# A change to a kernel

A Trainium2 kernel in raw Bass. Each change is traced through the code before it is run; then its result is given, and at the end why.

## The inputs

From the reference program:

~~~python
kernel_name = 'mk_cond_resid_d2_seqx_r4_93dc9a'
~~~

The reference program's inputs, by name, type and shape:

~~~text
x: float32 [16, 256, 256]
cond_256: float32 [16, 64]
mask_SxS_bk1: bool [256, 256]
L0_cond_Wq: float32 [256, 256]
L0_cond_Wk: float32 [256, 256]
L0_cond_Wv: float32 [256, 256]
L0_cond_Wo: float32 [256, 256]
L0_cond_g1w: float32 [256, 64]
L0_cond_g1b: float32 [256]
L0_cond_b1w: float32 [256, 64]
L0_cond_b1b: float32 [256]
L0_cond_g2w: float32 [256, 64]
L0_cond_g2b: float32 [256]
L0_cond_b2w: float32 [256, 64]
L0_cond_b2b: float32 [256]
L0_cond_gate_w: float32 [1024, 256]
L0_cond_hid_w: float32 [1024, 256]
L0_cond_out_w: float32 [256, 1024]
L1_cond_Wq: float32 [256, 256]
L1_cond_Wk: float32 [256, 256]
L1_cond_Wv: float32 [256, 256]
L1_cond_Wo: float32 [256, 256]
L1_cond_rms_scale: float32 [256]
L1_cond_Wc: float32 [512, 64]
L1_cond_bc: float32 [512]
~~~

## The kernel

This version passes the check below. Parts that the changes do not touch are left out, as marked.

~~~python
from contextlib import ExitStack
import concourse.bass as bass
from concourse import mybir
F32 = mybir.dt.float32
F32R = mybir.dt.float32r
BF16 = mybir.dt.bfloat16
I32 = mybir.dt.int32
U8 = mybir.dt.uint8
ACT = mybir.ActivationFunctionType
ALU = mybir.AluOpType
AX_X = mybir.AxisListType.X
P = 128
B = 16
T = 256
D = 256
H = 16
DH = D // H
HID = 1024
FC = D // P
TC = T // P
HC = HID // P
DT = 64
EPS = 1e-6
SCORE_SCALE = DH ** -0.5
PARTS = 6 * DH
MASKED = PARTS + 1
ROWS = MASKED + 3
# ... lines 28 to 30 left out
VW = 32
NEG = -1.0e38
VAR_TOP = 3.0e38
# ... lines 34 to 37 left out
FIRST, LAST = -3, 2 * B + 1
SPARE = B + 3
C_G1, C_B1, C_G2, C_B2, C_SHIFT, C_SCALE = 0, 2, 4, 6, 8, 10
CCH = 12
def stages(s):
    def layer(n):
        return None if n < 0 or n >= 2 * B else n // B
    at = {"N": s + 3, "A": s + 2, "V": s + 1, "B1": s + 1, "B2": s, "C": s - 1}
    found = {k: layer(n) for k, n in at.items()}
    found["C2"] = 0 if layer(s - 2) == 0 else None
    found["C3"] = 0 if layer(s - 3) == 0 else None
    found["R"] = 1 if layer(s - 2) == 1 else None
# ... lines 50 to 59 stand in the diff
        if g == 0 and L["A"] == 1:
            uses.append("Q")
        if g == 1 and L["C"] is not None:
            uses += ["T1a", "T1b"]
        if g == 1 and L["B2"] is not None:
            uses.append("sh1")
        if g == 1 and L["A"] == 0:
            uses.append("Q")
        if g == 2 and L["C"] is not None:
            uses.append("T2")
        if g == 3 and L["C"] is not None:
# ... lines 71 to 92 stand in the diff
    USES_BEFORE[_s + 1] = tuple(n + len(u) for n, u in zip(USES_BEFORE[_s], turns_of(_s)))
class Step:
    def __init__(self, s0, turn=None, full=True):
        self.s0, self.turn, self.full = s0, turn, full
        self.par = s0 % 2
        self.L = stages(s0)
        self.s = s0 if turn is None else turn * 2 + s0
    def n(self, ahead):
        return self.s + ahead
    def last(self):
        return Step(self.s0 - 1, self.turn, self.full)
    def bank(self, use):
        in_turn, small = turns_of(self.s0)
        spare = use in small
        at, banks = (small, 1) if spare else (in_turn, 2)
        k = USES_BEFORE[self.s0][spare] + at.index(use)
        before = k // banks
        if self.turn is not None:
            per = (USES_BEFORE[self.s0 + 2][spare] - USES_BEFORE[self.s0][spare]) // banks
            before = self.turn * per + before
        if spare:
            return 2, before
        return k % 2, before
# ... lines 116 to 119 left out
def after(eng, sem, count):
    if isinstance(count, int) and count <= 0:
        return
    eng.wait_ge(sem, count)
def run_steps(eng, step, short=None):
# ... lines 125 to 131 left out
    def layer_1(full):
# ... lines 133 to 137 left out
        for s in range(29, LAST + 1):
            step(Step(s, full=full))
    if short is None:
        layer_1(True)
    else:
        with eng.If(short() == 1):
# ... lines 144 to 150 stand in the diff
            return ctx.enter_context(nc.sbuf_tensor(name, shape, dt))
        def pb(name):
            return ctx.enter_context(nc.psum_tensor(name, [P, 512], F32))
        def sem(name):
            return ctx.enter_context(nc.semaphore(name))
        X = sb("X", [P, B, FC, T], F32)
# ... lines 157 to 167 left out
        nrm = sb("nrm", [P, FC, T], F32)
        xnh = [sb(f"xnh{i}", [P, FC, T], F32R) for i in range(2)]
        xnl = [sb(f"xnl{i}", [P, FC, T], F32R) for i in range(2)]
        dg = sb("dg", [P, 4, P], F32)
        crm = sb("crm", [P, FC, T], F32)
# ... lines 173 to 178 left out
        on = sb("on", [P, TC, H, DH], F32)
# ... lines 180 to 188 left out
        ident = sb("ident", [P, P], F32)
        identb = sb("identb", [P, P], BF16)
        ones = sb("ones", [P, P], F32)
        mean1 = sb("mean1", [P, 1], F32)
        cond = sb("cond", [P, CCH, B], F32)
# ... lines 194 to 199 stand in the diff
        nparts = sb("nparts", [P, TC, 3, 8], BF16)
        rows = sb("rows", [P, T], BF16)
        nT = rows[0:24, :]
        mask_row = rows[32:33, :]
        rsum = sb("rsum", [P, TC, H], F32)
# ... lines 205 to 212 left out
        s1ps = [pb(f"s1ps{i}") for i in range(2)]
        s2ps = [pb(f"s2ps{i}") for i in range(2)]
# ... lines 215 to 220 stand in the diff
        small_loaded = sem("small_loaded")
        raw_hi = sem("raw_hi")
# ... lines 223 to 227 left out
        stack_ones = sem("stack_ones")
# ... lines 229 to 232 left out
        cond_ready = sem("cond_ready")
# ... lines 234 to 238 left out
        sq_n = sem("sq_n")
        sq_c = sem("sq_c")
        z_ready = sem("z_ready")
# ... lines 242 to 248 stand in the diff
        c_affine = sem("c_affine")
        c_hi = sem("c_hi")
# ... lines 251 to 267 left out
        RAW = [
# ... lines 269 to 279 left out
        def flat(ap):
            return ap.rearrange("p a b -> p (a b)")
        block = ctx.enter_context(nc.Block())
        @block.sync
        def _(sp):
            def load_x(n):
                sp.dma_start(X[:, bass.ds(n, 1), :, :].rearrange("p o c t -> p (o c) t"),
                             xT[:, :, bass.ds(n * T, T)].rearrange("c p t -> p c t")).then_inc(x_loaded, 16)
            def load_raw(i):
                src = RAW[i][0]
                if i >= 2:
# ... lines 291 to 296 stand in the diff
            for i, buf in enumerate((y, rest, crm)):
                sp.dma_start(flat(buf[0:DT, :, :]), cond_w[:, 512 * i:512 * (i + 1)]).then_inc(small_loaded, 16)
            load_raw(0)
            for i, src in enumerate((mask, maskT)):
                sp.dma_start(hf[:, i, 0:P].bitcast(I32).rearrange("p (c t) -> p c t", c=TC), src)\
# ... lines 302 to 304 left out
            def write_parts(par, row, parts, written):
                for c in range(FC):
                    dst = bass.AP(scr[par].tensor, (6 * DH * c + row) * 8 * T,
                                  [[T, P], [DH * 8 * T, 3], [1, T]])
                    sp.dma_start(dst, parts[:, :, c, :]).then_inc(written, 16)
            def read_stack(par, half_):
                row = 0
                for parts in (3, 2, 1):
                    k = DH * parts
                    src = bass.AP(scr[par].tensor, half_ * 6 * DH * 8 * T,
                                  [[8 * T, k], [(6 * DH - k) * 8 * T, 2], [1, 8 * T]])
                    dst = stack[par][row:row + k, :, 8 * half_:8 * half_ + 8, :]
                    sp.dma_start(dst.rearrange("r o h t -> r o (h t)"), src).then_inc(stack_loaded[half_], 16)
# ... lines 318 to 322 left out
            def mask_row_in(st, half_):
                if st.s0 in (BRANCH - 1, BRANCH):
                    sp.wait_ge(mask_row_ready, 1)
                    sp.dma_start(kst[st.par][PARTS:MASKED, 8 * half_:8 * half_ + 8, :],
                                 mask_row[:, None, :].to_broadcast([1, 8, T])).then_inc(mask_row_loaded[half_], 16)
            def step(st):
                L, par = st.L, st.par
                registers = []
                def held(count):
                    if isinstance(count, int):
                        return count
                    registers.append(nc.sync.alloc_register(f"held{st.s0}_{len(registers)}"))
                    nc.sync.reg_mov(registers[-1], count)
# ... lines 336 to 341 stand in the diff
                heads_used = [held(UNITS * n_b2 + 8), held(UNITS * n_b2 + 16)]
                rows_used = [held(UNITS * n_b2), held(UNITS * (n_b2 - 1))]
# ... lines 344 to 348 left out
                result_made = held(st.n(-2 - B) + 1)
                def rows_in(half_):
                    after(sp, s2_full, rows_used[half_])
                    after(sp, *rows_made[half_])
# ... lines 353 to 358 stand in the diff
                        after(sp, swap_lo, m)
                        if m == 0:
                            sp.wait_ge(n_lo, B)
                            sp.wait_ge(n_hi, B)
                        sp.dma_start(nrm[:, :, :], w1[m].rearrange("(c p) n -> p c n", p=P)).then_inc(swap_loaded, 16)
                if L["N"] == 0 and st.s0 > FIRST:
                    after(sp, x_loaded, x_before)
                    load_x(n_x)
                if st.s0 == FIRST + 1:
                    load_raw(3)
# ... lines 369 to 374 stand in the diff
                    after(sp, q_low, a_split)
                    write_parts(par, 0, qp, q_written)
                    after(sp, k_low, a_split)
                    write_parts(par, 3 * DH, kp, k_written)
                    after(sp, q_written, a_written)
                    after(sp, k_written, a_written)
                    if L["B2"] is not None:
                        after(sp, s2_full, heads_used[0])
# ... lines 383 to 392 stand in the diff
                    mask_row_in(st, 1)
                    read_stack(par, 1)
# ... lines 395 to 397 left out
            sp.wait_ge(out_stored, 16 * B)
        @block.tensor
        def _(pe):
            mm = nc.tensor.matmul
# ... lines 402 to 407 left out
            for c in range(CCH):
                src = (y, rest, crm)[c // 4][0:DT, :, :].rearrange("p a b -> p (a b)")
                last = mm(acc[:, B * c:B * (c + 1)], src[:, P * (c % 4):P * (c % 4 + 1)],
                          cT[:, 0 if c < 8 else 1, :], start=True, stop=True)
            last.then_inc(cond_mm, 1)
            def open_bank(st, use):
                b, k = st.bank(use)
                after(pe, work_free[b], k)
                return work[b], work_full[b]
            def project_T(out, w, xh, xl, chunks=FC):
                for m in range(FC):
                    for c in range(chunks):
                        last = mm3(out[:, m * T:(m + 1) * T], Wh[:, w, c, P * m:P * (m + 1)],
# ... lines 421 to 511 left out
            def divide_in(st):
                after(pe, oT_ready, 2 * st.n(-1) + 2)
                for qh, use in enumerate(("T1a", "T1b")):
                    bank, full = open_bank(st, use)
                    for j in range(4):
                        last = nc.tensor.transpose(bank[:, P * j:P * (j + 1)], oT[:, j, P * qh:P * (qh + 1)],
                                                   ident[:, :])
                    last.then_inc(full, 1)
            def divide_out(st):
# ... lines 521 to 524 left out
                bank, full = open_bank(st, "T2")
                for m in range(FC):
                    for qh in range(TC):
                        src = on[:, qh, 8 * m:8 * m + 8, :].rearrange("p h d -> p (h d)")
                        last = nc.tensor.transpose(bank[:, T * m + P * qh:T * m + P * (qh + 1)], src,
                                                   ident[:, :])
                last.then_inc(full, 1)
            def value_projection(st):
# ... lines 533 to 535 left out
                bank, full = open_bank(st, "V")
                for t in range(TC):
                    for c in range(FC):
                        last = mm3(bank[:, D * t:D * (t + 1)], xnh[par][:, c, P * t:P * (t + 1)],
                                   xnl[par][:, c, P * t:P * (t + 1)], Wh[:, 2, c, :], Wl[:, 2, c, :],
                                   c == 0, c == FC - 1)
                last.then_inc(full, 1)
            def output_projection(st):
                b, k = st.bank("T2")
                after(pe, work_free[b], k + 1)
                bank, full = open_bank(st, "Wo")
                project_T(bank, 3, oh, ol).then_inc(full, 1)
            def qk_projection(st, use, w):
                after(pe, n_lo, st.n(2) + 1)
                bank, full = open_bank(st, use)
# ... lines 551 to 574 stand in the diff
                out = bank[0:24, 0:P].bitcast(BF16)
                for qh in range(TC):
                    last = nc.tensor.transpose(out[:, P * qh:P * (qh + 1)],
                                               nparts[:, qh, :, :].rearrange("p r h -> p (r h)"), identb[:, :])
                last.then_inc(full, 1)
            def count_hidden():
                pe.wait_ge(counts_in, 1)
                pe.wait_ge(cond_ready, 2)
                for qh in range(TC):
                    last = mm(acc[:, 0:T], ones[:, :], th[:, qh, :], start=qh == 0, stop=qh == TC - 1)
                last.then_inc(counts_ready, 1)
# ... lines 586 to 589 left out
            def step(st):
# ... lines 591 to 596 left out
                if st.s0 == 0:
                    pe.wait_ge(stack_ones, 6)
# ... lines 599 to 602 left out
                if st.s0 == SPARE:
                    pe.wait_ge(x1_ready, B)
                for g in range(SLOTS):
                    if L["C"] is not None:
                        if g == 1:
# ... lines 608 to 614 stand in the diff
                            shift_transpose(st, 0)
                    if g == 0 and L["A"] == 1:
                        query_projection(st)
                    if g == 0 and L["C"] is not None:
# ... lines 619 to 629 left out
                    if g == 3 and L["C"] is not None:
                        if st.s0 - 1 == B:
                            pe.wait_ge(swap_lo, 4)
                        output_projection(st)
                    if g == 1 and L["A"] == 0:
# ... lines 635 to 642 stand in the diff
                        value_projection(st)
                    if L["C2"] is not None:
                        swiglu_up(st, g)
                        if g >= 2:
# ... lines 647 to 657 stand in the diff
            run_steps(nc.tensor, step, short)
        @block.vector
        def _(dve):
            v = nc.vector
            def raw_low(i):
                _, hi, lo = RAW[i]
                dve.wait_ge(raw_loaded[i % 2], 16 * (i // 2 + 1))
                dve.wait_ge(raw_hi, i + 1)
                v.tensor_tensor(lo, flat(raw[i % 2]), hi.bitcast(F32), ALU.subtract).then_inc(raw_lo, 1)
            dve.wait_ge(cond_tanh, 1)
            v.tensor_scalar(cth[:, :], cth[:, :], 0.5, 0.5, ALU.mult, ALU.add).then_inc(setup, 1)
            dve.wait_ge(setup, 1)
            v.tensor_tensor(cT[:, 1, :], cth[:, :], cT[:, 0, :], ALU.mult).then_inc(cond_silu, 1)
            raw_low(0)
            def conditioning():
                dve.wait_ge(cond_mm, 1)
                v.tensor_tensor(cond[:, :, :], acc[:, 0:CCH * B].rearrange("p (c b) -> p c b", c=CCH),
                                cb[:, :][:, :, None].to_broadcast([P, CCH, B]), ALU.add).then_inc(setup, 1)
                dve.wait_ge(setup, 2)
                for c in range(FC):
                    v.tensor_scalar(cond[:, C_SCALE + c, :], cond[:, C_SCALE + c, :], 1.0,
                                    rs[:, c:c + 1], ALU.add, ALU.mult).then_inc(cond_ready, 1)
            def masks_and_path():
                dve.wait_ge(mask_loaded, 32)
                raw_mask, raw_maskT = (hf[:, i, 0:P].bitcast(U8).rearrange("p (c t) -> p c t", c=TC) for i in range(2))
                v.tensor_scalar(th[:, :, :], raw_mask, 1.0, None, ALU.mult).then_inc(counts_in, 1)
                v.tensor_scalar(msk[:, :, :], raw_mask, NEG, None, ALU.mult).then_inc(masks_ready, 1)
                v.tensor_scalar(mskT[:, :, :], raw_maskT, NEG, None, ALU.mult).then_inc(masks_ready, 1)
# ... lines 686 to 720 left out
            def opened(st, use):
                b, k = st.bank(use)
                after(dve, work_full[b], k + 1)
                return work[b], work_free[b]
            def divide(st):
                for qh, use in enumerate(("T1a", "T1b")):
                    bank, free = opened(st, use)
# ... lines 728 to 730 left out
                    v.tensor_tensor(on[:, qh, :, :], heads[:, :, 0:DH],
                                    rsum[:, qh, :][:, :, None].to_broadcast([P, H, DH]), ALU.mult)\
                     .then_inc(free, 1)
            def o_split(st):
                bank, free = opened(st, "T2")
                after(dve, o_high, st.n(-1) + 1)
                v.tensor_tensor(flat(ol[:, :, :]), bank[:, :], flat(oh[:, :, :]).bitcast(F32), ALU.subtract)\
                 .then_inc(free, 1)
            def qk_split(st, use, parts, hi_at, high):
                n = st.n(2)
                bank, free = opened(st, use)
                after(dve, high, n + 1)
                after(dve, k_low if use == "Q" else q_low, n if use == "Q" else n + 1)
                v.tensor_tensor(flat(rest[:, :, :]), bank[:, :],
                                parts[:, hi_at, :, :].rearrange("p c t -> p (c t)"), ALU.subtract).then_inc(free, 1)
            def attention_residual(st):
                n = st.n(-1)
                bank, free = opened(st, "Wo")
                after(dve, z_ready, n)
# ... lines 750 to 773 stand in the diff
                after(dve, tanh_ready, HC * n + i + 1)
                v.scalar_tensor_tensor(th[:, i % 2, :], th[:, i % 2, :], 1.0, bank[:, 0:T],
                                       ALU.add, ALU.mult).then_inc(silu_ready, 1)
                after(dve, silu_ready, HC * n + i + 1)
                after(dve, h_low, HC * n + i - 1)
                v.scalar_tensor_tensor(hf[:, i % 2, :], th[:, i % 2, :], 0.5, bank[:, T:2 * T],
                                       ALU.mult, ALU.mult).then_inc(free, 1)
            def step(st):
# ... lines 782 to 784 left out
                for g in range(SLOTS):
                    if g == 1 and L["C"] is not None:
                        divide(st)
                    if g == 2:
                        if L["C3"] is not None:
                            n = st.n(-3)
                            after(dve, down_done, HC * (n + 1))
                            x_n = X[:, bass.ds(n, 1), :, :].rearrange("p o c t -> p (o c t)")
                            v.tensor_tensor(x_n, acc[:, :], x_n, ALU.add).then_inc(x1_ready, 1)
                        if L["C"] is not None:
# ... lines 795 to 810 stand in the diff
                        maxima(st, g)
                        if g in (3, 7):
                            clamp_maxima(st, g // 4)
                    if g == 1 and L["A"] == 0:
                        qk_split(st, "Q", qp, 0, q_high)
                    if g == 3 and L["C"] == 0:
# ... lines 817 to 824 stand in the diff
                    if m is not None:
                        dve.wait_ge(swap_hi, m + 1)
                        v.tensor_tensor(Wl[:, m, :, :], nrm[:, :, :], Wh[:, m, :, :].bitcast(F32),
# ... lines 828 to 839 left out
        def _(act):
            a = nc.scalar
            def raw_high(i):
                act.wait_ge(raw_loaded[i % 2], 16 * (i // 2 + 1))
                a.copy(RAW[i][1], flat(raw[i % 2])).then_inc(raw_hi, 1)
            act.wait_ge(small_loaded, 16 * 6)
            a.activation(cth[:, :], cT[:, 0, :], ACT.Tanh, scale=0.5).then_inc(cond_tanh, 1)
            raw_high(0)
            def opened(st, use):
                b, k = st.bank(use)
                after(act, work_full[b], k + 1)
                return work[b], work_free[b]
            def exps(st, g):
                n = st.n(0)
                short = st.L["B2"] == 1 and not st.full
                for kh in key_halves(st.L["B2"], st.full):
# ... lines 856 to 861 left out
                    a.activation(E[:, exp_slot(st.L["B2"], st.full, g, kh), :], s2ps[g % 2 if short else u % 2][:, :], ACT.Exp,
                                 scale=SCORE_SCALE).then_inc(exp_done, 2 if short else 1)
# ... lines 864 to 872 left out
            def tanh(st, i):
# ... lines 874 to 877 left out
                a.activation(th[:, i % 2, :], bank[:, 0:T], ACT.Tanh, scale=0.5).then_inc(tanh_ready, 1)
# ... lines 879 to 883 left out
            def affine(st, buf, gain, shift, b, done, count):
                for c in range(FC):
                    a.activation(buf[:, c, :], buf[:, c, :], ACT.Identity,
                                 scale=cond[:, gain + c, bass.ds(b, 1)],
                                 bias=cond[:, shift + c, bass.ds(b, 1)]).then_inc(done, 1)
                after(act, done, count)
            def shift_store(st, half_):
                bank, free = opened(st, f"sh{half_}")
                after(act, shift_loaded[1 - half_], 48 * (st.n(0) + half_))
                a.copy(nT, bank[0:24, 0:P].bitcast(BF16)).then_inc(free, 1)
# ... lines 894 to 897 left out
            def middle(st, use, parts, mid):
                b, k = st.bank(use)
                after(act, work_free[b], k + 1)
# ... lines 901 to 908 stand in the diff
                    if g == 0 and L["C3"] is not None:
                        h_high_part(st.last(), st.n(-3), HC - 1)
                    if g == 2 and L["C"] is not None:
                        bank, _ = opened(st, "T2")
                        a.copy(flat(oh[:, :, :]), bank[:, :]).then_inc(o_high, 1)
# ... lines 914 to 920 left out
                    if g == 6 and st.s0 >= SPARE:
                        if L["B1"] is not None:
# ... lines 923 to 930 stand in the diff
                        exps(st, g)
                        if g == 1:
                            shift_store(st, 1)
                    if g == 5 and st.s0 < SPARE:
# ... lines 935 to 940 left out
                    if g == q_slot(L, 1):
                        bank, _ = opened(st, "K")
                        after(act, k_written, 32 * st.n(2))
# ... lines 944 to 957 stand in the diff
                    if g == 3 and L["V"] is not None:
                        bank, free = opened(st, "V")
# ... lines 960 to 965 stand in the diff
                        a.copy(xnh[1 - st.par][:, :, :],
                               X[:, bass.ds(n - B, 1), :, :].rearrange("p o c t -> p (o c) t")).then_inc(n_hi, 1)
                    if L["C2"] is not None:
                        tanh(st, g)
                        if g >= 1:
# ... lines 971 to 978 stand in the diff
                    if m is not None:
                        act.wait_ge(swap_loaded, 16 * (m + 1))
                        b, k = st.bank(("K", "K", "V", "Wo")[m])
                        act.wait_ge(work_full[b], k + 1)
                        a.copy(Wh[:, m, :, :], nrm[:, :, :]).then_inc(swap_hi, 1)
# ... lines 984 to 994 left out
        def _(pool):
            p = nc.gpsimd
            p.memset(ident[:, :], 0.0).then_inc(consts, 1)
# ... lines 998 to 1001 left out
            for i in range(2):
                last = p.memset(vaug[i][:, :, :, DH:VW], 0.0)
            last.then_inc(consts, 1)
# ... lines 1005 to 1008 left out
            p.tensor_copy(identb[:, :], ident[:, :]).then_inc(consts, 1)
            for i in range(2):
                last = p.memset(vaug[i][:, :, :, DH:DH + 1], 1.0)
            last.then_inc(consts, 1)
            def xb(n):
                return X[:, bass.ds(n, 1), :, :].rearrange("p o c t -> p (o c) t")
            def stack_constants(i):
                p.memset(kst[i][PARTS:ROWS, :, :].bitcast(F32), ONE_PAIR).then_inc(stack_ones, 1)
                p.memset(qst[i][PARTS:MASKED, :, :].bitcast(F32), ONE_PAIR).then_inc(stack_ones, 1)
                pool.wait_ge(stack_ones, 3 * i + 1)
                p.memset(kst[i][PARTS:MASKED, :, :].bitcast(F32), 0.0).then_inc(stack_ones, 1)
# ... lines 1020 to 1024 left out
            def shift_split(st, half_):
# ... lines 1026 to 1034 left out
                p.tensor_tensor(nparts[:, :, 0, :], nm, one, ALU.mult).then_inc(shift_order, 1)
# ... lines 1036 to 1038 left out
                p.tensor_tensor(nparts[:, :, 1, :], nrest[:, :, :], one, ALU.mult).then_inc(shift_order, 1)
                after(pool, shift_order, done + 3)
# ... lines 1041 to 1068 stand in the diff
                        n = st.n(-2)
                        after(pool, c_affine, 2 * (n + 1))
                        p.tensor_tensor(crm[:, :, :], crm[:, :, :], xb(n - B), ALU.add).then_inc(out_ready, 1)
# ... lines 1072 to 1080 stand in the diff
                        shift_split(st, 0)
                    if g == 4 and L["N"] == 1:
                        n = st.n(3)
                        after(pool, n_hi, n + 1)
                        if L["V"] is not None:
                            b, k = st.bank("V")
# ... lines 1087 to 1093 stand in the diff
                            n = st.n(-1)
                            p.tensor_tensor(xb(n), xb(n), y[:, :, :], ALU.add).then_inc(z_ready, 1)
                    if g == 7 and L["C"] == 0:
# ... lines 1097 to 1102 left out
                    shift_split(st, 1)
                if L["N"] == 0:
# ... lines 1105 to 1110 stand in the diff
                p.tensor_tensor(hl[:, i % 2, :], hf[:, i % 2, :], hh[:, i % 2, :].bitcast(F32),
                                ALU.subtract).then_inc(h_low, 1)
            run_steps(nc.gpsimd, step)
def kernel(**inputs):
# ... lines 1115 to 1120 left out
    def by_dim(name):
        return t(name).reshape(D, FC, H // FC, DH).transpose(0, 1, 3, 2).reshape(D, D)
    def chunks(vec):
        return vec.reshape(-1, P).T
    def words(m):
# ... lines 1126 to 1131 stand in the diff
        "w1": np.stack([by_dim("L1_cond_Wq"), by_dim("L1_cond_Wk"), t("L1_cond_Wv"), t("L1_cond_Wo")]),
        "condT": t("cond_256"),
        "cond_w": np.concatenate([t("L0_cond_g1w"), t("L0_cond_b1w"), t("L0_cond_g2w"), t("L0_cond_b2w"),
# ... lines 1135 to 1143 left out
    args = [nc.dram_tensor(k, v.shape, mybir.dt.from_np(v.dtype), kind="ExternalInput").ap()
            for k, v in arrays.items()]
    args.append(nc.dram_tensor("yT", (FC, P, B * T), F32, kind="ExternalOutput").ap())
# ... lines 1147 to 1150 left out
~~~

## The check

Each version is built for the chip and then run in the instruction-level simulator with its race detector on. The run must end, and the outputs must be finite and agree with the reference within bounds. A version can fail by a data race, a semaphore race, a deadlock, NaN or inf, wrong values, a read of memory that it has not written, or a refusal by the build. The simulator fills memory that was never written with NaN and refuses most reads of bytes that still belong to an earlier tile.

## Change 1, to the kernel above

~~~diff
--- before.py
+++ after.py
@@ -50,10 +50,12 @@
     return found
 def q_slot(L, later=0):
     return None if L["A"] is None else 1 - L["A"] + later
-def ms_slot(L):
+def norm_slot(L):
     if L["N"] == 0 or L["C"] == 0:
-        return 5
+        return 4
     return None if L["C"] is None else 6
+def norm_columns(L):
+    return 0 if L["N"] == 0 else 2, 4 if L["C"] is not None else 2
 def bank_uses(L):
     uses = []
     for g in range(SLOTS):
@@ -71,22 +73,18 @@
             uses.append("Wo")
         if g == q_slot(L, 1):
             uses.append("K")
-        if g == 1 and L["R"] is not None:
-            uses.append("bcR")
         if g == 3 and L["V"] is not None:
             uses.append("V")
-        if g == ms_slot(L):
+        if g == norm_slot(L) and L["C"] is not None:
             uses.append("ms")
         if g == 5 and L["B1"] is not None:
             uses.append("sh0")
         if L["C2"] is not None:
             uses.append(f"F{g}")
-        if g == 6:
-            uses += ["bcC"] * (L["C"] == 0) + ["bcN"] * (L["N"] == 0)
     return uses
 def turns_of(s):
     uses = bank_uses(stages(s))
-    small = [u for u in uses if s >= SPARE and u in ("sh0", "sh1", "bcR")]
+    small = [u for u in uses if s >= SPARE and u in ("sh0", "sh1")]
     return [u for u in uses if u not in small], small
 USES_BEFORE = {FIRST: (0, 0)}
 for _s in range(FIRST, LAST + 1):
@@ -144,7 +142,7 @@
             layer_1(False)
         with eng.Else():
             layer_1(True)
-def build(nc, xT, w0, w_ffn, w_out, w1, condT, cond_w, cond_b, rms_scale, mask, maskT, yT):
+def build(nc, xT, x_rows, w0, w_ffn, w_out, w1, condT, cond_w, cond_b, rms_scale, mask, maskT, yT):
     ctx = ExitStack()
     with ctx:
         def sb(name, shape, dt):
@@ -194,6 +192,7 @@
         var = sb("var", [P, 4], F32)
         power = sb("power", [P, 4], F32)
         rstd = sb("rstd", [P, 4], F32)
+        sums = sb("sums", [P, TC], F32)
         nmax = sb("nmax", [P, 2, TC, 8], F32)
         units = sb("units", [P, 8], F32)
         nrest = sb("nrest", [P, TC, 8], F32)
@@ -215,6 +214,7 @@
         pvps = pb("pvps")
         acc = pb("acc")
         work = [pb("work0"), pb("work1"), acc]
+        r_scr = nc.dram_tensor("r_scr", (P, 4), F32, kind="Internal").ap()
         scr = [nc.dram_tensor(f"scr{i}", (2, 6 * DH, 8 * T), BF16, kind="Internal").ap() for i in range(2)]
         x_loaded = sem("x_loaded")
         raw_loaded = [sem(f"raw_loaded{i}") for i in range(2)]
@@ -242,7 +242,10 @@
         work_full = [sem(f"work_full{i}") for i in range(3)]
         work_free = [sem(f"work_free{i}") for i in range(3)]
         rstd_ready = sem("rstd_ready")
-        diag_ready = sem("diag_ready")
+        rows_loaded, sums_ready = sem("rows_loaded"), sem("sums_ready")
+        var_ready = sem("var_ready")
+        rstd_written, rstd_spread = sem("rstd_written"), sem("rstd_spread")
+        n_normed, c_normed = sem("n_normed"), sem("c_normed")
         n_affine = sem("n_affine")
         n_hi = sem("n_hi")
         n_lo = sem("n_lo")
@@ -291,6 +294,9 @@
                     after(sp, raw_lo, i - 1)
                 sp.dma_start(raw[i % 2].rearrange("p a b -> p (a b)").rearrange(
                     "p (c n) -> p c n", c=src.shape[1]), src).then_inc(raw_loaded[i % 2], 16)
+            def load_rows(n):
+                sp.dma_start(flat(nrm[:, :, :]), x_rows[:, bass.ds(n * TC * D, TC * D)]).then_inc(rows_loaded, 16)
+            load_rows(0)
             load_x(0)
             for dst, s in ((cT[:, 0, :], condT), (cb[:, :], cond_b), (rs[:, :], rms_scale)):
                 sp.dma_start(dst, s).then_inc(small_loaded, 16)
@@ -336,6 +342,8 @@
                     return nc.sync.snap(registers[-1], min_val=0, max_val=1 << 20)
                 n_x, n_a, n_b1, n_b2 = st.n(3), st.n(2), st.n(1), st.n(0)
                 x_before = held(16 * n_x)
+                split_before = held(n_x)
+                spread_before, roots_made, roots_written = held(16 * n_x), held(n_x + 1), held(16 * (n_x + 1))
                 scratch_read = held(48 * (n_a - 1))
                 a_split = held(n_a + 1)
                 a_written = held(32 * (n_a + 1))
@@ -353,6 +361,15 @@
                     for r in range(3):
                         sp.dma_start(qst[par if half_ else 1 - par][MASKED + r:MASKED + r + 1, 8 * half_:8 * half_ + 8, :],
                                      rows[8 * r:8 * r + 8, :]).then_inc(shift_loaded[half_], 16)
+                def spread_roots():
+                    c0, c1 = norm_columns(L)
+                    after(sp, rstd_spread, spread_before)
+                    after(sp, rstd_ready, roots_made)
+                    k = c1 - c0
+                    sp.dma_start(bass.AP(r_scr.tensor, 0, [[k, P], [1, k]]), rstd[:, c0:c1]).then_inc(rstd_written, 16)
+                    after(sp, rstd_written, roots_written)
+                    sp.dma_start(flat(dg[:, c0:c1, :]),
+                                 bass.AP(r_scr.tensor, 0, [[0, P], [1, k * P]])).then_inc(rstd_spread, 16)
                 def load_swap(slot):
                     m = SWAPS.get((st.s0, slot))
                     if m is not None:
@@ -369,6 +386,9 @@
                 load_swap(4)
                 if L["B2"] is not None:
                     rows_in(1)
+                if L["N"] == 0 and st.s0 > FIRST:
+                    after(sp, n_lo, split_before)
+                    load_rows(n_x)
                 if L["A"] is not None:
                     for half_ in range(2):
                         after(sp, stack_loaded[half_], scratch_read)
@@ -383,10 +403,14 @@
                     mask_row_in(st, 0)
                     read_stack(par, 0)
                 load_swap(6)
+                if norm_slot(L) == 4:
+                    spread_roots()
                 if L["R"] is not None:
                     store_result(st.n(-2 - B), result_made)
                 if L["B1"] is not None:
                     rows_in(0)
+                if norm_slot(L) == 6:
+                    spread_roots()
                 if L["A"] is not None:
                     if L["B2"] is not None:
                         after(sp, s2_full, heads_used[1])
@@ -551,24 +575,13 @@
                 project_T(bank, w, xnh[st.par], xnl[st.par]).then_inc(full, 1)
             def mean_squares(st):
                 bank, full = open_bank(st, "ms")
-                jobs = []
-                if st.L["N"] == 0:
-                    after(pe, sq_n, st.n(3) + 1)
-                    jobs.append((nrm[:, :, :], 0))
-                if st.L["C"] is not None:
-                    after(pe, sq_c, st.n(-1) + 1)
-                    jobs.append((dg[:, :, :].rearrange("p (c u) t -> p c (u t)", c=FC), 2))
-                for src, col in jobs:
-                    for t in range(TC):
-                        for c in range(FC):
-                            last = mm(bank[:, col + t:col + t + 1], src[:, c, P * t:P * (t + 1)],
-                                      mean1[:, :], start=c == 0, stop=c == FC - 1, skip_group_check=True)
+                after(pe, sq_c, st.n(-1) + 1)
+                src = dg[:, :, :].rearrange("p (c u) t -> p c (u t)", c=FC)
+                for t in range(TC):
+                    for c in range(FC):
+                        last = mm(bank[:, t:t + 1], src[:, c, P * t:P * (t + 1)],
+                                  mean1[:, :], start=c == 0, stop=c == FC - 1, skip_group_check=True)
                 last.then_inc(full, 1)
-            def broadcast_rstd(st, use, col):
-                bank, full = open_bank(st, use)
-                after(pe, diag_ready, st.n(2 if use == "bcR" else 3) + 1)
-                mm(bank[:, 0:T], ones[:, :], dg[:, col:col + 2, :].rearrange("p a b -> p (a b)"),
-                   start=True, stop=True).then_inc(full, 1)
             def shift_transpose(st, half_):
                 bank, full = open_bank(st, f"sh{half_}")
                 after(pe, shift_parts, 2 * st.n(1 - half_) + half_ + 1)
@@ -608,7 +621,7 @@
                             divide_in(st)
                         if g == 2:
                             divide_out(st)
-                    if g == ms_slot(L):
+                    if g == norm_slot(L) and L["C"] is not None:
                         mean_squares(st)
                     if g == 5:
                         if L["B1"] is not None and st.s0 < SPARE:
@@ -635,8 +648,6 @@
                         query_projection(st)
                     if g == q_slot(L, 1):
                         qk_projection(st, "K", 1)
-                    if g == 1 and L["R"] is not None:
-                        broadcast_rstd(st, "bcR", 2)
                     if g == 3 and L["V"] is not None:
                         if st.s0 + 1 == B:
                             pe.wait_ge(swap_lo, 3)
@@ -647,11 +658,6 @@
                             swiglu_down(st.n(-2), g - 2)
                     if g < 2 and L["C3"] is not None:
                         swiglu_down(st.n(-3), HC - 2 + g)
-                    if g == 6:
-                        if L["C"] == 0:
-                            broadcast_rstd(st, "bcC", 2)
-                        if L["N"] == 0:
-                            broadcast_rstd(st, "bcN", 0)
             def short():
                 pe.wait_ge(flag_ready, 1)
                 return nc.tensor.value_load(short_flag[0:1, 0:1], min_val=0, max_val=1)
@@ -750,24 +756,30 @@
                 v.tensor_tensor(flat(y[:, :, :]), bank[:, :],
                                 X[:, bass.ds(n, 1), :, :].rearrange("p o c t -> p (o c t)"), ALU.add)\
                  .then_inc(free, 1)
-            def rsqrt(st):
-                lo = 0 if st.L["N"] == 0 else 2
-                hi = 4 if st.L["C"] is not None else 2
-                c = slice(lo, hi)
-                bank, free = opened(st, "ms")
-                v.tensor_scalar(var[:, c], bank[:, c], EPS, VAR_TOP, ALU.add, ALU.min).then_inc(free, 1)
-            def diagonals(st):
-                lo = 0 if st.L["N"] == 0 else 2
-                hi = 4 if st.L["C"] is not None else 2
-                c = slice(lo, hi)
-                after(dve, rstd_ready, st.n(3) + 1)
-                v.tensor_tensor(dg[:, c, :], ident[:, :][:, None, :].to_broadcast([P, hi - lo, P]),
-                                rstd[:, c][:, :, None].to_broadcast([P, hi - lo, P]), ALU.mult)\
-                 .then_inc(diag_ready, 1)
-            def normalize(st, use, dst, src):
-                bank, free = opened(st, use)
-                v.tensor_tensor(dst, src, bank[:, 0:T][:, None, :].to_broadcast([P, FC, T]), ALU.mult)\
-                 .then_inc(free, 1)
+            def variances(st):
+                if st.L["N"] == 0:
+                    n = st.n(3)
+                    after(dve, sq_n, n + 1)
+                    v.tensor_reduce(sums[:, :], nrm[:, :, :], AX_X, ALU.add).then_inc(sums_ready, 1)
+                    after(dve, sums_ready, n + 1)
+                    v.tensor_scalar(var[:, 0:2], sums[:, :], EPS, VAR_TOP, ALU.add, ALU.min).then_inc(var_ready, 1)
+                if st.L["C"] is not None:
+                    bank, free = opened(st, "ms")
+                    v.tensor_scalar(var[:, 2:4], bank[:, 0:2], EPS, VAR_TOP, ALU.add, ALU.min).then_inc(free, 1)
+            def spread(made, col):
+                c0, c1 = norm_columns(made.L)
+                after(dve, rstd_spread, 16 * (made.n(3) + 1))
+                by_row = flat(dg[:, c0:c1, :]).rearrange("q (p c) -> q c p", c=c1 - c0)
+                return by_row[:, col - c0:col - c0 + 2, :][:, None, :, :].to_broadcast([P, FC, TC, P])
+            def halves(buf):
+                return buf.rearrange("p c (t q) -> p c t q", t=TC)
+            def normalize_c(made):
+                v.tensor_tensor(halves(crm[:, :, :]), halves(y[:, :, :]), spread(made, 2), ALU.mult).then_inc(c_normed, 1)
+            def normalize_n(st):
+                after(dve, x_loaded, 16 * (st.n(3) + 1))
+                v.tensor_tensor(halves(nrm[:, :, :]),
+                                X[:, bass.ds(st.n(3), 1), :, :].rearrange("p o c (t q) -> p (o c) t q", t=TC),
+                                spread(st, 0), ALU.mult).then_inc(n_normed, 1)
             def swiglu(st, i):
                 n = st.n(-2)
                 bank, free = opened(st, f"F{i}")
@@ -795,16 +807,14 @@
                             o_split(st)
                         if L["R"] is not None:
                             after(dve, out_stored, 16 * (st.n(-2) - B))
-                            normalize(st, "bcR", crm[:, :, :], y[:, :, :])
-                    if g == ms_slot(L):
-                        rsqrt(st)
+                            normalize_c(st.last())
+                    if g == norm_slot(L):
+                        variances(st)
                     if g == 7:
                         if L["C"] == 0:
-                            normalize(st, "bcC", crm[:, :, :], y[:, :, :])
+                            normalize_c(st)
                         if L["N"] == 0:
-                            n = st.n(3)
-                            normalize(st, "bcN", nrm[:, :, :],
-                                      X[:, bass.ds(n, 1), :, :].rearrange("p o c t -> p (o c) t"))
+                            normalize_n(st)
                     if g == 0 and L["A"] == 1:
                         qk_split(st, "Q", qp, 0, q_high)
                     if L["B1"] is not None:
@@ -817,8 +827,6 @@
                         attention_residual(st)
                     if g == q_slot(L, 1):
                         qk_split(st, "K", kp, 2, k_high)
-                    if (g == 7 and L["C"] == 1) or (g == 6 and (L["N"] == 0 or L["C"] == 0)):
-                        diagonals(st)
                     if L["C2"] is not None:
                         swiglu(st, g)
                     m = SWAPS.get((st.s0, g))
@@ -901,8 +909,6 @@
                 a.copy(parts[:, 1, :, :], rest[:, :, :]).then_inc(mid, 1)
             def step(st):
                 L = st.L
-                if st.s0 == FIRST:
-                    act.wait_ge(cond_ready, 2)
                 if st.s0 == 0:
                     act.wait_ge(raw_lo, 4)
                 for g in range(SLOTS):
@@ -923,8 +929,7 @@
                             shift_store(st, 0)
                     if g == 7 and L["C"] == 0:
                         n = st.n(-1)
-                        b, k = st.bank("bcC")
-                        after(act, work_free[b], k + 1)
+                        after(act, c_normed, n + 1)
                         affine(st, crm, C_G2, C_B2, n, c_affine, 2 * (n + 1))
                         a.copy(xch[1 - st.par][:, :, :], crm[:, :, :]).then_inc(c_hi, 1)
                     if L["B2"] is not None:
@@ -944,14 +949,12 @@
                         a.copy(kp[:, 2, :, :].rearrange("p c t -> p (c t)"), bank[:, :]).then_inc(k_high, 1)
                     if g == 2 and L["R"] is not None:
                         n = st.n(-2)
-                        b, k = st.bank("bcR")
-                        after(act, work_free[b], k + 1)
+                        after(act, c_normed, n + 1)
                         affine(st, crm, C_SCALE, C_SHIFT, n - B, c_affine, 2 * (n + 1))
                     if g == 3 and L["C"] == 1:
                         bank, free = opened(st, "Wo")
                         if L["R"] is not None:
-                            b, k = st.bank("bcR")
-                            after(act, work_free[b], k + 1)
+                            after(act, c_normed, st.n(-2) + 1)
                         else:
                             act.wait_ge(z_ready, B)
                         a.copy(flat(y[:, :, :]), bank[:, :]).then_inc(free, 1)
@@ -960,6 +963,10 @@
                         after(act, pv_done, 2 * st.n(0))
                         a.copy(vaug[1 - st.par][:, :, :, 0:DH],
                                bank[:, :].rearrange("p (t h d) -> p t h d", t=TC, h=H)).then_inc(free, 1)
+                    if g == 3 and L["N"] == 0:
+                        n = st.n(3)
+                        after(act, rows_loaded, 16 * (n + 1))
+                        a.activation(nrm[:, :, :], nrm[:, :, :], ACT.Square, scale=D ** -0.5).then_inc(sq_n, 1)
                     if g == 4 and L["N"] == 1:
                         n = st.n(3)
                         after(act, x1_ready, n - B + 1)
@@ -971,8 +978,9 @@
                             h_high_part(st, st.n(-2), g - 1)
                     if g == 7 and L["N"] == 0:
                         n = st.n(3)
-                        b, k = st.bank("bcN")
-                        after(act, work_free[b], k + 1)
+                        if st.s0 == FIRST:
+                            act.wait_ge(cond_ready, 2)
+                        after(act, n_normed, n + 1)
                         affine(st, nrm, C_G1, C_B1, n, n_affine, 2 * (n + 1))
                         a.copy(xnh[1 - st.par][:, :, :], nrm[:, :, :]).then_inc(n_hi, 1)
                     m = SWAPS.get((st.s0, g))
@@ -1041,28 +1049,21 @@
                 p.tensor_tensor(nparts[:, :, 2, :], nrest[:, :, :], nparts[:, :, 1, :],
                                 ALU.subtract).then_inc(shift_parts, 1)
             def inverse_roots(st):
-                c = slice(0 if st.L["N"] == 0 else 2, 4 if st.L["C"] is not None else 2)
-                b, k = st.bank("ms")
-                after(pool, work_free[b], k + 1)
+                c = slice(*norm_columns(st.L))
+                if st.L["N"] == 0:
+                    after(pool, var_ready, st.n(3) + 1)
+                if st.L["C"] is not None:
+                    b, k = st.bank("ms")
+                    after(pool, work_free[b], k + 1)
+                after(pool, rstd_written, 16 * st.n(3))
                 p.tensor_tensor(rstd[:, c], var[:, c], power[:, c], ALU.pow).then_inc(rstd_ready, 1)
             def step(st):
                 L = st.L
                 for g in range(SLOTS):
                     if g == 0 and L["C3"] is not None:
                         h_low_part(st.n(-3), HC - 1)
-                    if g == 3 and st.s0 == FIRST:
-                        pool.wait_ge(sq_n, 1)
-                        for i in range(2):
-                            stack_constants(i)
-                        pool.wait_ge(stack_ones, 6)
                     if g == q_slot(L):
                         low_q(st, qp, 0, 2, q_mid, q_low)
-                    if g == 2:
-                        if L["N"] == 0:
-                            n = st.n(3)
-                            after(pool, x_loaded, 16 * (n + 1))
-                            after(pool, n_lo, n)
-                            p.tensor_tensor(nrm[:, :, :], xb(n), xb(n), ALU.mult).then_inc(sq_n, 1)
                     if g == q_slot(L, 1):
                         low_q(st, kp, 2, 0, k_mid, k_low)
                     if g == 2 and L["R"] is not None:
@@ -1072,9 +1073,7 @@
                     if g == 3 and L["C"] is not None:
                         b, k = st.bank("Wo")
                         after(pool, work_free[b], k + 1)
-                        b, k = st.bank("bcR") if L["R"] is not None else \
-                            st.last().bank("bcN" if st.last().L["N"] == 0 else "bcC")
-                        after(pool, work_full[b], k + 1)
+                        after(pool, c_normed, st.n(-1))
                         p.tensor_tensor(dg[:, :, :].rearrange("p (c u) t -> p c (u t)", c=FC),
                                         y[:, :, :], y[:, :, :], ALU.mult).then_inc(sq_c, 1)
                     if g == 4 and L["B1"] is not None:
@@ -1087,7 +1086,7 @@
                             after(pool, work_full[b], k + 1)
                         p.tensor_tensor(xnl[1 - st.par][:, :, :], xb(n - B),
                                         xnh[1 - st.par][:, :, :].bitcast(F32), ALU.subtract).then_inc(n_lo, 1)
-                    if g == ms_slot(L):
+                    if g == norm_slot(L):
                         inverse_roots(st)
                     if g == 5:
                         if L["C"] == 0:
@@ -1105,6 +1104,11 @@
                     after(pool, n_hi, st.n(3) + 1)
                     p.tensor_tensor(xnl[1 - st.par][:, :, :], nrm[:, :, :],
                                     xnh[1 - st.par][:, :, :].bitcast(F32), ALU.subtract).then_inc(n_lo, 1)
+                if st.s0 == FIRST:
+                    pool.wait_ge(n_lo, 1)
+                    for i in range(2):
+                        stack_constants(i)
+                    pool.wait_ge(stack_ones, 6)
             def h_low_part(n, i):
                 after(pool, h_high, HC * n + i + 1)
                 after(pool, down_done, HC * n + i - 1)
@@ -1126,6 +1130,7 @@
         return np.ascontiguousarray(m).view(np.int32).reshape(TC, P, T // 4).transpose(1, 0, 2)
     arrays = {
         "xT": a["x"].transpose(2, 0, 1).reshape(FC, P, B * T),
+        "x_rows": a["x"].reshape(B, TC, P, D).transpose(2, 0, 1, 3).reshape(P, B * TC * D),
         "w0": np.stack([by_dim("L0_cond_Wq"), by_dim("L0_cond_Wk"), t("L0_cond_Wv"), t("L0_cond_Wo")]),
         "w_ffn": np.stack([t("L0_cond_gate_w"), t("L0_cond_hid_w")]),
         "w_out": t("L0_cond_out_w"),
~~~

### Trace

1. The hunks, in order.
- `norm_slot` replaces `ms_slot` (5 becomes 4); `norm_columns` gives (c0, c1).
- Bank uses `bcR`, `bcC`, `bcN` go; `ms` stays only with `L["C"]`.
- New input `x_rows`, buffer `sums` [P, 2], DRAM `r_scr` [P, 4], semaphores `rows_loaded`, `sums_ready`, `var_ready`, `rstd_written`, `rstd_spread`, `n_normed`, `c_normed`; `diag_ready` goes.
- SP: `load_rows` into `nrm`; `spread_roots` moves `rstd` through `r_scr` into `dg`.
- PE: `mean_squares` keeps the C job at columns 0:2; `broadcast_rstd` goes.
- DVE: `variances`, `spread`, `normalize_c`, `normalize_n` replace `rsqrt`, `diagonals`, `normalize`.
- ACT: Square of `nrm` at g=3; `bc*` waits become `c_normed`/`n_normed`; the `cond_ready` wait moves to g=7.
- Pool: new waits in `inverse_roots`; the square of X goes; the `dg` guard becomes `c_normed`; `stack_constants` moves to the end of step FIRST.
- Host: `x_rows`.

2. Counts. N=0 for s=-3..12, C=0 for s=1..16, C=1 for s=17..32, R=1 for s=18..33. `norm_slot` is 4 for s=-3..16, 6 for s=17..32, None at 33. Each of these steps has one spread, number s+3 from 0, which equals `st.n(3)`. So `rstd_ready` reaches n+1, and `rstd_written` and `rstd_spread` reach 16(n+1). These match `roots_made`, `roots_written` and `16 * (made.n(3) + 1)`. `c_normed` gets 16 increments at g=7 of s=1..16. At s=18 `normalize_c` makes it 17, and ACT waits `st.n(-2) + 1` = 17. At s=33 both give 32.

3. Layout. For k=4 the first DMA puts `rstd[p, c]` at p·4+c, and the second gives every partition that 512-element row. `"q (p c) -> q c p"` at [q, c, p] is `rstd[p, c]`. `halves` indexes token t·128+p, which agrees with `x_rows` [p, b, tc, d] and with the lhsT columns of `mean_squares`. Square with scale 1/16 yields x²/256, and the reduce over D gives the mean. For k=2, `r_scr` elements 0..255 are written and exactly those are read. Step 18 passes `st.last()`, whose columns (2,4) give `by_row[:, 0:2]`. The patterns have 4 dims with partitions in dim 0, all operands are SBUF or a single PSUM input, and both DMA sides are contiguous in the last dim. Values hold.

4. `nrm`. `load_rows(n)` waits `n_lo >= n`, which follows pool's read of `nrm`, itself after `n_hi` (ACT copy). Square waits `rows_loaded`, the reduce waits `sq_n`, and `tensor_scalar` waits `sums_ready`. `normalize_n` rewrites `nrm` after `rstd_spread`, which descends from `var_ready`. The next `load_rows` is issued only after `n_lo >= n`, which is downstream of ACT's previous `rows_loaded` wait, so one load is in flight. The swap DMA waits `n_lo >= B` at m=0. The pool block removed took `x_loaded` with it, and `normalize_n` restores that wait.

5. `var`, `rstd`, `r_scr`. Can `var` be rewritten before pool's pow of the previous step? For s≤16 DVE waits `rstd_spread` at g=7 of the previous step, downstream of that pow. For s≥18 it waits at g=2 for the spread of s-1. At s=17 the g=7 wait of step 16 covers it. `rstd` is guarded by `after(pool, rstd_written, 16 * st.n(3))`, and `r_scr` by `after(sp, rstd_spread, spread_before)`.

6. `dg`, spread DMA against earlier readers. With C set, the spread follows `rstd_ready` ← `work_free` of `ms` ← `work_full` of `ms`, so PE has read the squares, and `sq_c` follows the `c_normed` wait. At s=-2..0 it follows `var_ready`, from a load that waited `n_lo >= n`, which descends from `n_normed` of the previous step. Ordered.

7. `dg`, pool's square at g=3 against `normalize_n` of the previous step. The old guard waited on the last PE reader of `dg`: `bcR`, `bcN` or `bcC`. The new guard is `after(pool, c_normed, st.n(-1))`. At s=2 this is `c_normed >= 1`, met by `normalize_c` of step 1. `normalize_n` of step 1 is issued after it and also reads `dg`, so this wait alone leaves it uncovered; at s=1 the count is 0 and `after` returns. Is there another edge? At the end of every step with `L["N"] == 0` pool runs `after(pool, n_hi, st.n(3) + 1)`. `n_hi` comes from ACT's copy after `after(act, n_normed, n + 1)`. Pool thus passes a wait downstream of `normalize_n(s-1)` before step s begins, for s-1=-3..12. That line closes the gap.

8. The same square in later steps. At s=14..17 the only reader is `normalize_c(s-1)`, count s-1, matched. At s=18 the reader is `normalize_c(st.last())` at g=2 of the same step, increment 17, and `st.n(-1)` = 17. At s=32 the wait is 31 and the increment is number 31. Exact throughout.

9. `crm` and `y`. `normalize_c` has lost its `opened` wait. It reads `y` after the spread, which descends from `sq_c` and `work_free` of `Wo`, the write of `y`. ACT's overwrite of `y` at C=1 waits `c_normed` where `L["R"]` is set; at s=17 ACT has already waited `c_normed` at g=7 of step 16. Layer-0 readers of `crm` beside ACT's printed `affine` and copy stand in lines left out; the old order to them through PE's `bcC` position cannot be checked here.

10. Deadlock. SP at step s issues `load_rows` after `rows_in(1)`, which needs ACT's `shift_store` at g=1, before ACT's g=3 wait. SP then waits `q_low` and `k_low`, made at pool g≤2, then `s2_full >= heads_used[0]` (`UNITS * n_b2 + 8`), then the spread. PE no longer waits on any root, and ACT waits `n_normed` only at g=7, whose place relative to `exps` is after the first half of the heads. `load_swap(4)` precedes it and `load_swap(6)` waits only on `swap_lo`; for s≥13 no `load_rows` remains. For slot 6, `rows_in(0)` needs ACT g=5 below SPARE and g=6 from SPARE on, and the spread is consumed at DVE g=2 of the next step; `heads_used[1]` comes after the spread in SP order. At s=33 DVE needs the spread of 32, already issued. `SWAPS` and `UNITS` are left out.

11. Bank turns. At s=-3 no `work` bank is used by the printed uses. In the dynamic loops `per` divides the in-turn uses of two steps by 2. For s=1..12 each step drops `bcC` and `bcN`, an even change; from SPARE on `bcR` leaves the small list only. The loop bounds are left out, so parity at other ranges is unchecked.

12. `acc` and FIRST. ACT's `cond` reads start at g=7 of FIRST, behind the moved wait. `pool.wait_ge(n_lo, 1)` precedes `stack_constants`, and PE still waits `stack_ones >= 6` at s=0. SP's first `read_stack` writes rows below PARTS at s=-2, apart from the memset rows. SP allocates four more registers per step; whether they are freed and the limit are not printed.

13. Weighing. No printed line gives an unordered access, a short count or a cycle. The open points are unseen: `crm` readers, loop bounds, SP registers. The riskiest new access is pool's square into `dg` against `normalize_n`'s read, closed by `after(pool, n_hi, st.n(3) + 1)`. The version is expected to pass, with a data race the likeliest alternative.

Verdict before the run: it passes the check (chance of passing: 66 in 100).

### Result

The version passed the check. It also gave the right result on a Trainium2 chip.

## Why change 1 passed

A near version failed with a data race:

~~~text
RaceCondition: Serialization hazard (Pool instruction with Q7 core 6 writing SBUF partitions 96-111 then Pool instruction with Q7 core 0 writing SBUF partitions 96-111): the earlier instruction is Pool instruction #18 and engine Pool is only synchronized with Pool instructions through #17 when the current instruction issues; two Q7 cores both reading, or both writing, the same 16 SBUF partitions at the same time can corrupt data and hang the Pool engine (seen on trn2 hardware). Make the Pool engine wait for the earlier instruction's completion before it issues the current one.
Earlier instruction:
[cut]
~~~

From that version to this one:

~~~diff
--- before.py
+++ after.py
@@ -1106,4 +1106,5 @@
                                     xnh[1 - st.par][:, :, :].bitcast(F32), ALU.subtract).then_inc(n_lo, 1)
                 if st.s0 == FIRST:
+                    pool.wait_ge(n_lo, 1)
                     for i in range(2):
                         stack_constants(i)
~~~

The most fragile place is the moved `stack_constants` block. It now runs on Pool at the end of step FIRST, directly behind `p.tensor_tensor(xnl[1 - st.par][:, :, :], nrm[:, :, :], ..., ALU.subtract).then_inc(n_lo, 1)`, whose output is declared over all P partitions. The next instruction is `p.memset(kst[i][PARTS:ROWS, :, :].bitcast(F32), ONE_PAIR)`, with PARTS = 6·16 = 96 and ROWS = 100.

The near version's message names Pool instruction #18, with Q7 core 6 writing partitions 96-111, followed by core 0 writing 96-111, with Pool synchronized only through #17. The pair is cut from the message; it is likely the subtract and that memset.

The deciding rule comes from the message: two Q7 cores writing the same 16 partitions at once need a completion wait, and it names partitions only, not shared bytes. The Trainium skill's "GPSIMD Engine Reference" says consecutive Pool instructions are no barrier between cores.

`pool.wait_ge(n_lo, 1)` holds Pool until that subtract, the first `n_lo` increment to run among the printed lines, completes. In the kernel before the change, `pool.wait_ge(sq_n, 1)` did this job behind Pool's square. The near version on a chip: not run.

The trace in hindsight. Steps 6 to 8 closed the `dg` hazards correctly, step 7 through `after(pool, n_hi, st.n(3) + 1)`. Step 12 noted that `pool.wait_ge(n_lo, 1)` precedes `stack_constants` but gave no hazard for it; it checked the memsets only against `read_stack` rows and PE's wait, missing the Q7 core rule.

Step 12 is false in "SP allocates four more registers per step": `held` returns an int count unchanged, so the four new calls allocate only where `turn` is set.

Steps 9, 10, 11 and 12 rested on left-out lines (`crm` readers, `SWAPS`, `UNITS`, loop bounds, registers). The pass settles these for this run: no race, deadlock or build refusal.

To carry over. When a change moves a Pool instruction that writes a partial partition range (here a memset starting at partition 96) behind another Pool instruction writing those partitions from a different start partition, so that different Q7 cores write the same 16 partitions, even in a different buffer, check that Pool waits for the earlier instruction's completion, or drains, in between.
